# Two-layer relational graph convolution with residual and layer norm

A Trainium2 kernel in Tile, and a series of changes to it. Each change is traced through the code, then its result is given.

The edge list is cut into runs of `RUN` = 672 edges. `runs` handles 128 of them at once: it closes up the edges that are not self-loops on the Vector engine and scatters them into the DRAM buffer `FULL`, and `loops_of` scatters the self-loops' relations into `LREL`. `rows_of` reads `FULL` back and transposes it into the per-tile columns `src`, `key` and `rel`. `chunked` then walks `C` chunks of `K` = 10 tiles once per layer: it gathers source rows on the Pool queue, sums them by slot on TensorE with weighted one-hot matrices, applies the bases and adds the result per node group in a `ps_n` bank, which `finish` evacuates. The stages are Python generators advanced in turn, so the order of their `next` calls is the traced order, and dependencies derived from tile accesses place waits between engines and DMAs.

## The inputs

The reference program's inputs, by name, type and shape:

~~~text
x: float32 [50000, 128]
src: int32 [850000]
dst: int32 [850000]
edge_type_16: int32 [850000]
L0_gnn_basis1: float32 [8, 128, 128]
L0_gnn_w_comp1: float32 [16, 8]
L0_gnn_loop_w1: float32 [128, 128]
L0_gnn_bias1: float32 [128]
L0_gnn_basis2: float32 [8, 128, 128]
L0_gnn_w_comp2: float32 [16, 8]
L0_gnn_loop_w2: float32 [128, 128]
L0_gnn_bias2: float32 [128]
~~~

## The kernel

This version passes the check below. Parts that the changes do not touch are left out, as marked.

~~~python
from contextlib import ExitStack
import concourse.bass as bass
import concourse.tile as tile
from concourse import mybir
from concourse._compat import with_exitstack
from concourse.bass import ds
F32 = mybir.dt.float32
I32 = mybir.dt.int32
BF16 = mybir.dt.bfloat16
U8 = mybir.dt.uint8
U16 = mybir.dt.uint16
AF = mybir.ActivationFunctionType
OP = mybir.AluOpType
AX = mybir.AxisListType
PSUM = bass.MemoryType.PSUM
DRAM = bass.MemoryType.DRAM
P = 128
EPR = 850000
ROW = 10
WN = 12
K = P // WN
S = K * WN
RUN = 672
HALF = K // 2
LIVE = HALF * P
BITS = 6
LK = 64
LBITS = 10
FETCH = 2
AT = 8
PER = 5
Q = AT // 2
BANK = 512
WEIGHTS = AT * PER * 8
BITS_AT_ONCE = BANK - WEIGHTS
RING = 6
J = 4
NEAR = 128
BATCH = 4
LAG = BATCH + 2
EPS = 1e-5
def divisor(n, most):
    return max(d for d in range(1, most + 1) if n % d == 0)
@with_exitstack
def tile_rgcn_resnorm(
    ctx: ExitStack,
    tc: tile.TileContext,
    x: bass.AP,
    edges: bass.AP,
    row_last: bass.AP,
    basis1: bass.AP,
    w_comp1: bass.AP,
    loop_w1: bass.AP,
    bias1: bass.AP,
    basis2: bass.AP,
    w_comp2: bass.AP,
    loop_w2: bass.AP,
    bias2: bass.AP,
    out: bass.AP,
):
    nc = tc.nc
    N, D = x.shape
    NR, NB = w_comp1.shape
    E = edges.shape[1] // 3
    R, M = -(-E // RUN), E - N
    C = -(-M // (K * P))
    NG = -(-R // P)
    GN, NGR = J * P, -(-N // (J * P))
    T = P // NR // 2
    ROWS = list(range(0, 2 * C, P)) if 2 * C <= P else [0, *range(P - 8, 2 * C, P)]
    NP = NG * P * LIVE
    def needed(j):
        end = min(2 * C, ROWS[j + 1] if j + 1 < len(ROWS) else 2 * C) * LIVE
        return min(NG - 1, -(-(end + LIVE) * E // (M * RUN * P)) - 1) if j else 0
    assert D == P and N >= P and edges.shape[0] == 1 and AT * NR == P and PER * NB * WN <= BANK and 2 * K * NB + NB * NR + NR + 1 <= WEIGHTS and WN <= NR and K <= T * J and PER == HALF and S <= P and C >= 4 and M > 0 and N % C == 0 and N % J == 0 and J * D == BANK and C % BATCH == 1 and C > 4 * BATCH and RUN - LK // 2 == LIVE and 2 * C <= NG * P and N <= 1 << 16 and E % ROW == 0
    full, rest = divmod(N, P)
    U = divisor(full, 15)
    assert E < 1 << 24 and 2 * N < 1 << 24
    dram = ctx.enter_context(tc.tile_pool(name="dram", bufs=1, space=DRAM))
    H1 = dram.tile([N, D], F32, name="H1")
    FULL = dram.tile([2 * NP, 2], F32, name="FULL")
    NL = -(-(N + LK) // GN) * GN
    LREL = dram.tile([2 * NL, 1], I32, name="LREL")
    consts = ctx.enter_context(tc.tile_pool(name="consts", bufs=1))
    ps_c = ctx.enter_context(tc.tile_pool(name="ps_c", bufs=1, space=PSUM))
    col = consts.tile([P, P], F32, name="col")
    nc.gpsimd.iota(col, pattern=[[1, P]], base=0, channel_multiplier=0, allow_small_or_imprecise_dtypes=True)
    part = consts.tile([P, 1], F32, name="part")
    nc.gpsimd.iota(part, pattern=[[0, 1]], base=0, channel_multiplier=1, allow_small_or_imprecise_dtypes=True)
    ident = consts.tile([P, P], F32, name="ident")
    nc.vector.tensor_scalar(ident, col, part, None, op0=OP.is_equal)
    fixed = ps_c.tile([P, BANK], F32, name="fixed")
# ... lines 93 to 95 left out
    grid = of_rel[:, :WN]
    eps = consts.tile([P, 1], F32, name="eps")
    nc.vector.memset(eps, EPS)
    COMP, BASIS, LOOP, BIAS = [], [], [], []
    def weighed():
        for n, (basis, w_comp, loop_w, bias) in enumerate(
            ((basis1, w_comp1, loop_w1, bias1), (basis2, w_comp2, loop_w2, bias2))
        ):
            bs = consts.tile([P, NB, D], F32, name=f"basis{n}")
            nc.scalar.dma_start(bs, basis.rearrange("b i o -> i b o"))
            BASIS.append(bs)
            wc = consts.tile([P, NR, NB], F32, name=f"comp{n}")
            nc.scalar.dma_start(
                wc, bass.AP(tensor=w_comp.tensor, offset=w_comp.offset, ap=[[0, P], [NB, NR], [1, NB]])
            )
            COMP.append(wc)
            lw = consts.tile([P, D], F32, name=f"loop{n}")
            nc.scalar.dma_start(lw, loop_w)
            LOOP.append(lw)
            b = consts.tile([P, D], F32, name=f"bias{n}")
            nc.scalar.dma_start(b, bass.AP(tensor=bias.tensor, offset=bias.offset, ap=[[0, P], [1, D]]))
            BIAS.append(b)
    ps_a = ctx.enter_context(tc.tile_pool(name="ps_a", bufs=2, space=PSUM))
    ps_o = ctx.enter_context(tc.tile_pool(name="ps_o", bufs=3, space=PSUM))
    ps_n = ctx.enter_context(tc.tile_pool(name="ps_n", bufs=2, space=PSUM))
    def gather(to, of, idx):
        return nc.gpsimd.indirect_dma_start(
            out=to, out_offset=None, in_=of, in_offset=bass.IndirectOffsetOnAxis(ap=idx, axis=0)
        )
    def turned(h, m, sb):
        tp = ps_o.tile([P, BANK], F32, name="po")
        nc.tensor.transpose(tp[:, :m], h, ident[:m, :m])
        hT = sb.tile([P, P], F32, name="hT")
        nc.scalar.copy(hT[:, :m], tp[:, :m])
        return hT[:, :m]
    def column(j, first, ap):
        return bass.AP(tensor=edges.tensor, offset=edges.offset + j * E + first, ap=ap)
    rows = [consts.tile([P, D], F32, name=f"g{i}") for i in range(RING * PER)]
    src = consts.tile([P, 2 * C * HALF], I32, name="src")
    key = consts.tile([P, 2 * C * HALF], U8, name="key")
    rel = consts.tile([P, 2 * C * HALF], U8, name="rel")
    node4 = consts.tile([P, C], F32, name="node4")
    which = consts.tile([P, C, J], U8, name="which")
    col4 = consts.tile([P, P], F32, name="col4")
    nc.gpsimd.iota(col4, pattern=[[J, P]], base=0, channel_multiplier=0, allow_small_or_imprecise_dtypes=True)
    first_of = consts.tile([1, C], F32, name="first_of")
    apart_by = consts.tile([P, 1], F32, name="apart_by")
    bad = consts.tile([1, 1], I32, name="bad")
    squares = consts.tile([P, NG], F32, name="squares")
    odd = consts.tile([P, 1], F32, name="odd")
    picked = consts.tile([P, 5 * NG + len(ROWS) + 2], F32, name="picked")
    ones = consts.tile([P, P], F32, name="ones")
    place = consts.tile([P, RUN], F32, name="place")
    bit = fixed[:, WEIGHTS:].bitcast(I32)
    spread = [consts.tile([HALF, S], F32, name=f"spread{h}") for h in range(2)]
    within = consts.tile([P, 1], F32, name="within")
    odd_i = consts.tile([P, 1], I32, name="odd_i")
    nc.gpsimd.iota(odd_i, pattern=[[0, 1]], base=0, channel_multiplier=1)
    nc.vector.tensor_scalar(odd_i, odd_i, 1, None, op0=OP.bitwise_and)
    nc.vector.tensor_copy(odd, odd_i)
    nc.vector.tensor_scalar(apart_by, odd, float(NP), None, op0=OP.mult)
# ... lines 157 to 160 left out
    def set_up(pool):
        for h in range(2):
# ... lines 163 to 169 left out
            ahead = pool.tile([HALF, S], F32, name="ahead")
            nc.vector.tensor_scalar(ahead, spread[h], 0.0, None, op0=OP.is_ge)
            nc.vector.scalar_tensor_tensor(spread[h], spread[h], float(WN), ahead, op0=OP.is_lt, op1=OP.mult)
        later = pool.tile([HALF, 1], F32, name="later")
        nc.vector.tensor_scalar(later, part[:HALF], float(HALF), None, op0=OP.add)
        po = ps_o.tile([P, BANK], F32, name="po")
        nc.tensor.matmul(po[:S, :1], spread[0], part[:HALF], start=True, stop=False)
        nc.tensor.matmul(po[:S, :1], spread[1], later, start=False, stop=True)
        nc.vector.scalar_tensor_tensor(within[:S], po[:S, :1], float(-WN), part[:S], op0=OP.mult, op1=OP.add)
        yield
        none = pool.tile([P, NL // P], I32, name="none")
        nc.vector.memset(none, 0)
        for h in range(2):
            nc.sync.dma_start(LREL[h * NL : (h + 1) * NL].rearrange("(p k) o -> p (k o)", p=P), none)
        yield
    def read(j, to, first, step, length):
        whole = max(0, min(P, (E - length - first) // step + 1))
        at = j * E + first
        if whole:
            nc.sync.dma_start(
                to[:whole], bass.AP(tensor=edges.tensor, offset=edges.offset + at, ap=[[step, whole], [1, length]])
            )
        for row in range(whole, P):
            left = min(E - first - row * step, length)
            if left > 0:
                nc.sync.dma_start(
                    to[row : row + 1, :left],
                    bass.AP(tensor=edges.tensor, offset=edges.offset + at + row * step, ap=[[left, 1], [1, left]]),
                )
    def closed_up(word, low, last, bits, wanted=None):
        for b in range(bits):
            step = 1 << b
            end = last - step
            if wanted is not None:
                end = min(end, wanted + (1 << bits) - (2 << b))
            for a in range(0, end, BITS_AT_ONCE):
                k = min(BITS_AT_ONCE, end - a)
                nc.vector.tensor_scalar(
                    bit[:, :k], word[:, a + step : a + step + k], 1 << low + b, None, op0=OP.bitwise_and
                )
                moved = nc.vector.copy_predicated(word[:, a : a + k], bit[:, :k], word[:, a + step : a + step + k])
            yield moved
    def runs(g, pool, asked):
        r0 = g * P
        m = min(P, R - r0)
        word = pool.tile([P, RUN], I32, name="word")
        d_i = pool.tile([P, RUN + 1], I32, name="d_i")
        r_i = pool.tile([P, RUN], I32, name="r_i")
        ends = r0 * RUN + P * RUN + 1 > E
        if ends:
            nc.vector.memset(word, 0)
            nc.vector.memset(d_i, N)
            nc.vector.memset(r_i, 0)
        read(1, d_i, r0 * RUN, RUN, RUN + 1)
        read(0, word, r0 * RUN, RUN, RUN)
        read(2, r_i, r0 * RUN, RUN, RUN)
        s_i = pool.tile([P, RUN], I32, name="s_i")
        if ends:
            nc.vector.memset(s_i, 0)
        read(0, s_i, r0 * RUN, RUN, RUN)
        if g:
            yield
        halves = word.bitcast(U16).rearrange("p (e h) -> p e h", h=2)
        quarters = word.bitcast(U8).rearrange("p (e q) -> p e q", q=4)
        first = pool.tile([P, 1], F32, name="run_first")
        nc.vector.tensor_copy(first, d_i[:, 0:1])
        k_f = pool.tile([P, RUN], F32, name="k_f")
        nc.vector.tensor_scalar(k_f, d_i[:, :RUN], first, None, op0=OP.subtract)
        filled = nc.scalar.copy(quarters[:, :, 3], r_i)
        loop = pool.tile([P, RUN], F32, name="loop_f")
        nc.vector.tensor_tensor(loop, d_i[:, 1:], d_i[:, :RUN], op=OP.subtract)
        nc.vector.scalar_tensor_tensor(quarters[:, :, 2], loop, 0.0, k_f, op0=OP.is_equal, op1=OP.mult)
        loops = pool.tile([P, 1], F32, name="loops")
        nc.vector.tensor_tensor(loops, d_i[:, RUN:], d_i[:, 0:1], op=OP.subtract)
        taken = pool.tile([P, 1], F32, name="taken")
        if ends:
            nc.vector.tensor_scalar(taken, part, float(m - 1), float(RUN), op0=OP.is_lt, op1=OP.mult)
            some = pool.tile([P, 1], F32, name="some")
            nc.vector.tensor_scalar(
                some, part, float(m - 1), float(min(RUN, E - (r0 + m - 1) * RUN)), op0=OP.is_equal, op1=OP.mult
            )
            nc.vector.tensor_add(taken, taken, some)
            nc.vector.tensor_tensor(taken, taken, loops, op=OP.subtract)
        else:
            nc.vector.tensor_scalar(taken, loops, -1.0, float(RUN), op0=OP.mult, op1=OP.add)
        to = pool.tile([P, 1], F32, name="to")
        nc.vector.scalar_tensor_tensor(to, part, float(RUN), first, op0=OP.mult, op1=OP.subtract)
        nc.vector.tensor_scalar(to, to, float(r0 * RUN), 0.0, op0=OP.add, op1=OP.max)
        to_i = pool.tile([P, 1], I32, name="to_i")
        nc.vector.scalar_tensor_tensor(to_i, to, float(NP - LIVE), apart_by, op0=OP.min, op1=OP.add)
        full = pool.tile([P, LIVE, 2], F32, name="full")
        nc.vector.memset(full, 0.0)
        for h in range(2):
            nc.sync.dma_start(
                FULL[h * NP + r0 * LIVE : h * NP + (r0 + P) * LIVE].rearrange("(p e) w -> p e w", e=LIVE), full
            )
        yield filled
        yield from closed_up(word, 16, RUN, BITS)
        real = pool.tile([P, LIVE], F32, name="real")
        nc.vector.tensor_scalar(real, place[:, :LIVE], taken, None, op0=OP.is_lt)
        nc.vector.tensor_tensor(full[:, :, 0], halves[:, :LIVE, 0], real, op=OP.mult)
        both = pool.tile([P, LIVE], F32, name="both")
        nc.vector.scalar_tensor_tensor(
            both, quarters[:, :LIVE, 3], float(1 << 16), quarters[:, :LIVE, 2], op0=OP.mult, op1=OP.add
        )
        nc.vector.scalar_tensor_tensor(full[:, :, 1], both, first, real, op0=OP.add, op1=OP.mult)
        yield
        nc.gpsimd.indirect_dma_start(
            out=FULL,
            out_offset=bass.IndirectOffsetOnAxis(ap=to_i[:m], axis=0),
            in_=full[:m].rearrange("p e w -> p (e w)"),
            in_offset=None,
        )
        yield
        yield from loops_of(g, pool, m, d_i, k_f, r_i, loop, loops, asked)
        nc.vector.scalar_tensor_tensor(
            k_f, loop, 1.0, loop, op0=OP.mult, op1=OP.mult, accum_out=squares[:, g : g + 1]
# ... lines 287 to 298 left out
        nc.vector.tensor_scalar(
            picked[:, 5 * g + 2 : 5 * g + 3], loops, float((1 << BITS) - 1), None, op0=OP.is_le
        )
        before = [ROWS[j + 1] for j in range(len(ROWS) - 1) if needed(j) < g]
        nc.vector.tensor_scalar(
            picked[0:1, 5 * g + 3 : 5 * g + 4],
            d_i[0:1, 0:1],
            float(r0 * RUN - max(before, default=0) * LIVE),
            None,
            op0=OP.is_le,
        )
        yield
    def loops_of(g, pool, m, d_i, k_f, r_i, loop, loops, asked):
        word = pool.tile([P, RUN], I32, name="l_word")
        halves = word.bitcast(U16).rearrange("p (e h) -> p e h", h=2)
        nc.scalar.activation(halves[:, :, 0], r_i, AF.Identity, bias=1.0)
        nc.vector.tensor_tensor(k_f, place, k_f, op=OP.subtract)
        yield
        nc.vector.tensor_tensor(halves[:, :, 1], k_f, loop, op=OP.mult)
        yield
        yield from closed_up(word, 16, RUN, LBITS, LK)
        rel = pool.tile([P, LK], I32, name="l_rel")
        nc.vector.scalar_tensor_tensor(
            rel, col[:, :LK], loops, halves[:, :LK, 0], op0=OP.is_lt, op1=OP.mult
        )
        to = pool.tile([P, 1], I32, name="l_to")
        nc.vector.scalar_tensor_tensor(to, odd, float(NL), d_i[:, 0:1], op0=OP.mult, op1=OP.add)
        yield
        nc.vector.tensor_scalar(picked[0:1, 5 * g + 4 : 5 * g + 5], d_i[0:1, 0:1], float(asked()), None, op0=OP.is_ge)
        nc.gpsimd.indirect_dma_start(
            out=LREL,
            out_offset=bass.IndirectOffsetOnAxis(ap=to[:m], axis=0),
            in_=rel[:m],
            in_offset=None,
        )
        yield
    def rows_of(j, pool):
        r0 = ROWS[j]
        m = (ROWS[j + 1] if j + 1 < len(ROWS) else 2 * C) - r0
        parts = [pool.tile([P, LIVE, 2], F32, name=name) for name in ("full", "parts")]
        for h in range(2):
            nc.sync.dma_start(
                parts[h][:m],
                FULL[h * NP + r0 * LIVE : h * NP + (r0 + m) * LIVE].rearrange("(p e) w -> p e w", e=LIVE),
            )
        if j:
            yield
        srcf = pool.tile([P, LIVE], F32, name="both")
        nc.vector.tensor_tensor(srcf[:m], parts[0][:m, :, 0], parts[1][:m, :, 0], op=OP.add)
        node = pool.tile([P, RUN], I32, name="word")[:, :LIVE]
        nc.vector.tensor_tensor(node[:m], parts[0][:m, :, 1], parts[1][:m, :, 1], op=OP.add)
        halves = node.bitcast(U16).rearrange("p (e h) -> p e h", h=2)
        yield
        def put(of, to):
            at = to[:, r0 * HALF : (r0 + m) * HALF].rearrange("e (r k) -> e k r", k=HALF)
            for k0 in range(0, HALF, BANK // P):
                n = min(BANK // P, HALF - k0)
                tp = ps_a.tile([P, BANK], F32, name="pa")
                for k in range(n):
# ... lines 358 to 360 left out
                t = tp[:, : n * P].rearrange("e (k r) -> e k r", r=P)[:, :, :m]
                if to is src:
                    placed = nc.vector.tensor_scalar(at[:, k0 : k0 + n, :], t, float(N - 1), None, op0=OP.min)
                else:
# ... lines 365 to 367 left out
        begin = pool.tile([P, HALF], F32, name="begin")
        tiles = halves[:m, :, 0].rearrange("p (k e) -> p k e", e=P)
        nc.vector.tensor_copy(begin[:m], tiles[:, :, 0])
        keyf = pool.tile([P, RUN], I32, name="l_word").bitcast(F32)[:, :LIVE]
# ... lines 372 to 377 left out
        if (r0 + m) * LIVE > M:
            last = pool.tile([P, 1], F32, name="last")
# ... lines 380 to 382 left out
            beyond = pool.tile([P, LIVE], F32, name="real")
# ... lines 384 to 387 left out
        relf = pool.tile([P, LIVE], F32, name="relf")
# ... lines 389 to 393 left out
        po = ps_o.tile([P, BANK], F32, name="po")
        nc.tensor.transpose(po[:HALF, :m], begin[:m], ident[:m, :m])
        offs = pool.tile([HALF, P], F32, name="offs")
# ... lines 397 to 401 left out
        po = ps_o.tile([P, BANK], F32, name="po")
        for h in range(2):
            nc.tensor.matmul(po[:S, :cs], spread[h], half[:, :, h], start=h == 0, stop=h == 1)
        at_i = pool.tile([P, P // 2], I32, name="at_i")
        nc.vector.tensor_scalar(at_i[:S, :cs], po[:S, :cs], within[:S], None, op0=OP.add)
        j_i = pool.tile([P, P // 2], I32, name="j_i")
# ... lines 408 to 427 left out
    def count_up(pool):
        last = 5 * NG + len(ROWS)
        off = pool.tile([1, C], F32, name="off_all")
        even = pool.tile([1, C], F32, name="even")
# ... lines 432 to 449 left out
        pick = pool.tile([P, 2], F32, name="pick")
        nc.vector.tensor_reduce(pick[:, 0:1], squares, AX.X, OP.add)
        nc.vector.tensor_reduce(pick[:, 1:2], picked, AX.X, OP.add)
        total = ps_o.tile([P, BANK], F32, name="po")
        nc.tensor.matmul(total[:1, :2], ones[:, 0:1], pick, start=True, stop=True)
        off = pool.tile([1, 2], F32, name="off2")
# ... lines 456 to 460 left out
    def normed(t, k, m, to, sb):
        st = sb.tile([P, k, 6], F32, name="st")
        mv = sb.tile([P, k, 2], F32, name="mv")
        for j in range(k):
            nc.vector.bn_stats(st[:m, j, :], t[:, j, :])
            nc.vector.bn_aggr(mv[:m, j, :], st[:m, j, :])
        sd = sb.tile([P, k], F32, name="sd")
        nc.scalar.activation(sd[:m], mv[:m, :, 1], AF.Sqrt, bias=eps[:m])
        yield
        rs = sb.tile([P, k], F32, name="rs")
        nc.vector.reciprocal(rs[:m], sd[:m])
        nm = sb.tile([P, k], F32, name="nm")
        nc.vector.scalar_tensor_tensor(nm[:m], mv[:m, :, 0], -1.0, rs[:m], op0=OP.mult, op1=OP.mult)
        yield
        for j in range(k):
            nc.scalar.activation(to[:, j, :], t[:, j, :], AF.Identity, bias=nm[:m, j : j + 1], scale=rs[:m, j : j + 1])
    def chunked():
        with (
            tc.tile_pool(name="pr", bufs=1) as pr,
            tc.tile_pool(name="hp", bufs=2) as hp,
            tc.tile_pool(name="sb", bufs=3) as sb,
        ):
            def ks(c):
                return min(K, -(-M // P) - c * K)
            ALONE = C - BATCH - 1
            def nodes(g):
                return min(GN, N - g * GN) // J
            def first(g):
                return max(0, -(-(g * GN - NEAR) // (N // C)) - 1)
            def final(g):
                return min(C - 1, ((g + 1) * GN - 1 + NEAR) // (N // C))
            def of_group(of, g):
                return of[g * GN : g * GN + nodes(g) * J, :].rearrange("(p j) d -> p j d", j=J)
            def summed_over(kinds, k):
                terms = hp.tile([P, T * J, NB, NR], F32, name="terms", bufs=1)[:, :k]
                nc.vector.tensor_tensor(
                    terms,
                    kinds[:, :, None, :].to_broadcast([P, k, NB, NR]),
                    table[:, None, :, :].to_broadcast([P, k, NB, NR]),
                    op=OP.mult,
                )
                return terms
            def weights(c):
                k = ks(c) + (ks(c + 1) if c + 1 < C else 0)
                kinds = hp.tile([P, 2 * K, NR], BF16, name="kinds", bufs=1)[:, :k]
                nc.vector.tensor_tensor(
                    kinds,
                    of_rel[:, None, :NR].to_broadcast([P, k, NR]),
                    rel[:, c * K : c * K + k, None].to_broadcast([P, k, NR]),
                    op=OP.is_equal,
                )
                for at in range(0, k, K):
                    k1 = min(K, k - at)
                    terms = summed_over(kinds[:, at : at + k1], k1)
                    pm = fixed[:, at * NB : (at + K) * NB].rearrange("p (k b) -> p k b", b=NB)
                    nc.vector.tensor_reduce(pm[:, :k1], terms, AX.X, OP.add)
                    weighed_for[c + at // K] = pm
                    yield
            def loop_weights(g, n):
                few = min(T, NGR - g)
                which_rel = hp.tile([P, 2, T, J], I32, name="lrel", bufs=1)
# ... lines 522 to 531 left out
                both = hp.tile([P, 2, T * J, NR], BF16, name="both_kinds", bufs=1)
# ... lines 533 to 544 left out
                lw = hp.tile([P, T * J, NB], F32, name="lw")
                nc.vector.tensor_reduce(lw[:, : few * J], terms, AX.X, OP.add)
                yield lw.rearrange("p (t j) b -> p j t b", t=T)
            def from_itself(g, of, n):
                m = nodes(g)
                h = sb.tile([P, J, D], F32, name="h_own", bufs=1)
# ... lines 551 to 559 left out
                po = ps_o.tile([P, BANK], F32, name="po")
# ... lines 561 to 564 left out
                hT = sb.tile([P, J, P], F32, name="hT", bufs=2)
# ... lines 566 to 568 left out
                ls = sb.tile([P, J, D], F32, name="ls")
# ... lines 570 to 573 left out
                for j in range(J):
                    for b in range(0, NB, few):
                        hb = ps_o.tile([P, BANK], F32, name="po")
# ... lines 577 to 593 left out
            def slots(c, k, aT, n):
                for _ in range(NB):
                    yield
                ps = ps_o.tile([P, BANK], F32, name="po")
                for b in range(NB):
                    nc.tensor.matmul(
                        ps[: k * WN, :D], aT[:, b, : k * WN], BASIS[n][:, b, :], start=b == 0, stop=b == NB - 1
                    )
                yield spread_out(c, ps[:, :D])
            def spread_out(c, of):
                k = ks(c) * WN
                st = sb.tile([P, J, D], F32, name="slots", bufs=BATCH)
                nc.vector.tensor_tensor(
                    st[:k],
                    of[:k, None, :].to_broadcast([k, J, D]),
                    which[:k, c, :, None].to_broadcast([k, J, D]),
                    op=OP.mult,
                )
                return st
            def slots_of_batch(c, aT, st, n):
                for _ in range(2):
                    yield
                ps = ps_o.tile([P, BANK], F32, name="po")
# ... lines 617 to 620 left out
                by_slot = sb.tile([P, BATCH * S], F32, name="by_slot", bufs=1)
# ... lines 622 to 624 left out
                po = ps_o.tile([P, BANK], F32, name="po")
# ... lines 626 to 634 left out
            def masks_of(c):
                k, masks = ks(c) * WN, []
                for g in range(NGR):
                    if first(g) <= c <= final(g):
                        own = sb.tile([P, P], F32, name=f"own{g % 2}", bufs=2)
                        nc.vector.tensor_scalar(
                            own[:k], col4[:k], node4[:k, c : c + 1], float(-g * GN), op0=OP.subtract, op1=OP.is_equal
                        )
                        masks.append((g, own[:k]))
                return masks
            def to_nodes(c, n):
                k, ended = ks(c) * WN, []
                of = st.pop(c)
                for g, own in masks.pop(c):
                    m = nodes(g)
                    if c == first(g):
                        sums[g] = ps_n.tile([P, BANK], F32, name="pn")
                        if n:
                            xw = xws[g] = sb.tile([P, J, D], F32, name="xw", bufs=2)
                            nc.sync.dma_start(xw[:m], of_group(x, g))
                    nc.tensor.matmul(
                        sums[g],
                        own,
                        of[:k].rearrange("s j d -> s (j d)"),
                        start=c == first(g),
                        stop=c == final(g),
                    )
                    if c == first(g):
                        hT = hTs.pop(g)
                        for j in range(J):
                            nc.tensor.matmul(
                                sums[g][:m, j * D : (j + 1) * D], hT[:, j, :m], LOOP[n], start=False, stop=False
                            )
                    if c == final(g):
                        ended.append(g)
                return ended
            def finish(g, n):
                m = nodes(g)
                ls = lss.pop(g)[:m]
                nc.vector.tensor_tensor(ls, sums.pop(g)[:m].rearrange("p (j d) -> p j d", j=J), ls, op=OP.add)
                if n == 0:
                    yield
                    nc.scalar.activation(ls, ls, AF.Relu)
                    nc.sync.dma_start(of_group(H1, g), ls)
                else:
                    nc.vector.scalar_tensor_tensor(ls, ls, 0.0, xws.pop(g)[:m], op0=OP.max, op1=OP.add)
                    yield
                    yield from normed(ls, J, m, ls, sb)
                    nc.sync.dma_start(of_group(out, g), ls)
                yield
            def done(steps):
                for _ in steps:
                    pass
            loaded, stored = [0], [1]
            rest_of_set_up = set_up(pr)
            next(rest_of_set_up)
            first_runs = runs(0, pr, lambda: 0)
            filled = next(first_runs)
            for _ in range(BITS + 2):
                next(first_runs)
            first_rows = rows_of(0, pr)
            next(first_rows)
            placed = next(first_rows)
            beginning = ExitStack()
            beginning.enter_context(tc.issue_after(placed.ins))
            with tc.issue_after(filled.ins):
                weighed()
            done(rest_of_set_up)
            done(first_rows)
            ready = [0]
            def later_rows():
                g = 0
                for j in range(1, len(ROWS)):
                    while g < needed(j):
                        g += 1
                        yield from runs(g, pr, lambda: loaded[0])
                        stored[0] = g + 1
                    yield from rows_of(j, pr)
# ... lines 713 to 720 left out
            for n, of in enumerate((x, H1)):
                weighed_for = {}
                aTs, st, hots, masks, sums, lss, xws, hTs, lws, ending = {}, {}, {}, {}, {}, {}, {}, {}, [], []
                by = hp.tile([P, NB + 1, D], F32, name="by", bufs=1)
                def hot_of(c):
                    pm = weighed_for.pop(c)
                    own = hp.tile([P, K, WN], BF16, name="own")
                    nc.vector.tensor_tensor(
                        own[:, : ks(c)],
                        grid[:, None, :].to_broadcast([P, ks(c), WN]),
                        key[:, c * K : c * K + ks(c), None].to_broadcast([P, ks(c), WN]),
                        op=OP.is_equal,
                    )
                    hot = hp.tile([P, K, NB, WN], F32, name="hot", bufs=3)
                    nc.vector.tensor_tensor(
                        hot[:, : ks(c)],
                        pm[:, : ks(c), :, None].to_broadcast([P, ks(c), NB, WN]),
                        own[:, : ks(c), None, :].to_broadcast([P, ks(c), NB, WN]),
                        op=OP.mult,
                    )
                    return hot
                def sum_up(c):
                    at = c % BATCH * S
                    for st[c] in slots(c, ks(c), aTs[c // BATCH][:, :, at : at + S], n):
                        yield
                def added_in(c):
                    if c < ALONE + 2:
                        return [c - LAG] if c >= LAG else []
                    at = ALONE - BATCH + 2 * (c - ALONE - 2)
                    return [at, at + 1] if c < C else list(range(at, C))
                def own_of_all():
                    for g in range(NGR):
                        while now[0] < min(first(g) + LAG - 5, C - LAG - 2):
                            yield
                        if n == 0 and g % T == 0:
                            end = min(N, (g + T) * GN)
                            while stored[0] < min(NG, -(-(end + NEAR) * E // (N * RUN * P))):
                                next(coming)
                            loaded[0] = end
                        yield from from_itself(g, of, n)
                        made[0] = g + 1
                def add(c):
                    for g in to_nodes(c, n):
                        assert made[0] > g
                        ending.append(finish(g, n))
                def beside(t, c, owning, summing, weighing):
# ... lines 767 to 770 left out
                    if c < ALONE + 2:
                        if t in (1, 3, 6, 9):
                            next(summing, None)
                    elif 1 <= t <= 4:
                        for _ in range(NB // 4):
                            next(summing, None)
                        if t == 4:
                            done(summing)
                            if c == C - 1:
                                done(sum_up(c - 1))
                    if t in (2, 6, 9) and ending:
                        if next(ending[0], 0) == 0:
                            ending.pop(0)
                    if t == 8:
                        for one in added_in(c):
                            add(one)
                tiles = -(-M // P)
                def row_of(t):
                    turn, k = divmod(n * tiles + t, RING * PER)
                    return rows[k if turn % 2 == 0 else k // PER * PER + PER - 1 - k % PER]
                def fetch(some):
                    for t in some:
                        if t < tiles:
                            gather(row_of(t), of, src[:, t : t + 1])
                now, made = [0], [0]
                owning = own_of_all()
                for c in range(C):
                    now[0] = c
                    if n == 0 and c:
                        next(coming, None)
                        while ready[0] + 1 < len(ROWS) and 2 * min(C, c + FETCH + 5) > ROWS[ready[0] + 1]:
                            next(coming)
                    if c == 0:
                        fetch(range(RING * PER))
                        nc.vector.tensor_copy(table, COMP[n].rearrange("p r b -> p b r"))
                        weighing = weights(0)
                        done(weighing)
                        hots[0] = hot_of(0)
                        hots[1] = hot_of(1)
                        if n == 0:
                            done(first_runs)
                    if c % 2 == 0 and c + 2 < C:
                        weighing = weights(c + 2)
                    hot = hots.pop(c)
                    if c % BATCH == 0:
                        aTs[c // BATCH] = hp.tile([P, NB, BATCH * S], F32, name="aT")
                    aT, place_of = aTs[c // BATCH], c % BATCH * S
                    if c >= ALONE + 2:
                        if c == ALONE + 2:
                            done(summing)
                        summing = sum_up(c - 2)
                    elif c % BATCH == 0:
                        summing = slots_of_batch(c - BATCH, aTs[c // BATCH - 1], st, n) if c else iter(())
                    for k in range(0, K, PER):
                        m = min(PER, ks(c) - k)
                        if m > 0:
                            pa = ps_a.tile([P, BANK], F32, name="pa")
                        for i in range(PER):
# ... lines 829 to 836 left out
                            if i == m - 1:
                                at = c * K + k + RING * PER
                                fetch(range(at, at + PER))
                                nc.scalar.copy(
                                    aT[:, :, place_of + k * WN : place_of + (k + m) * WN].rearrange(
                                        "d b (i w) -> d i b w", w=WN
                                    ),
# ... lines 844 to 846 left out
                    if c + 2 < C:
                        hots[c + 2] = hot_of(c + 2)
                    for one in added_in(c + 1) if c + 1 < C else ():
                        masks[one] = masks_of(one)
                    if n == 0 and c == 3:
                        beginning.close()
                    if n == 0 and c == C - 1:
                        done(coming)
                        count_up(pr)
                done(owning)
                for one in added_in(C):
                    masks[one] = masks_of(one)
                    if one == C - 1:
                        done(sum_up(one))
                    add(one)
                for each in ending:
                    done(each)
            ordered.close()
    def summed():
        L1 = dram.tile([N, D], F32, name="L1")
        L2 = dram.tile([N, D], F32, name="L2")
        with tc.tile_pool(name="io", bufs=2) as io, tc.tile_pool(name="sbf", bufs=2) as sb:
            before = io.tile([P, P], F32, name="before", bufs=1)
            nc.vector.tensor_scalar(before, col, part, None, op0=OP.is_lt)
            def components(rl, p, n):
                hot = sb.tile([P, ROW, NR], F32, name="hot")
# ... lines 873 to 878 left out
                each = sb.tile([P, ROW, NB, NR], F32, name="each", bufs=1)
# ... lines 880 to 885 left out
                comp = sb.tile([P, ROW, NB], F32, name="comp")
                nc.vector.tensor_reduce(comp[:p], each[:p], AX.X, OP.add)
                return comp[:p]
            def load(of, n0, k, m, name):
                t = io.tile([P, U, D], F32, name=name)
                nc.sync.dma_start(t[:m, :k, :], of[ds(n0, k * m), :].rearrange("(j p) d -> p j d", p=m))
                return t
            def looped(h, n, L, m, n0):
                op = ps_n.tile([P, BANK], F32, name="pn")[:, :D]
                nc.tensor.matmul(op[:m], turned(h, m, sb), LOOP[n], start=True, stop=True)
                s = sb.tile([P, D], F32, name="sl")
                nc.vector.tensor_add(s[:m], op[:m], BIAS[n][:m])
                nc.sync.dma_start(L[ds(n0, m), :], s[:m])
            def hidden_looped(s, xt, m, n0):
                t = sb.tile([P, D], F32, name="tf")
                nc.scalar.activation(t[:m], s, AF.Relu)
                nc.sync.dma_start(H1[ds(n0, m), :], t[:m])
                looped(t[:m], 1, L2, m, n0)
            def norm(s, xt, m, n0):
                t = sb.tile([P, D], F32, name="tf")
                nc.vector.scalar_tensor_tensor(t[:m], s, 0.0, xt, op0=OP.max, op1=OP.add)
                for _ in normed(t[:m, None, :], 1, m, t[:m, None, :], sb):
                    pass
                nc.sync.dma_start(out[ds(n0, m), :], t[:m])
            def nodes(of, then, also=None):
                def body(n0, k, m):
                    ht = load(of, n0, k, m, "ht")
                    xt = load(also, n0, k, m, "xf") if also is not None else None
                    for j in range(k):
                        then(ht[:m, j, :], xt[:m, j, :] if xt is not None else None, m, n0 + j * m)
                with tc.For_i(0, full // U, 1) as i:
                    body(i * (U * P), U, P)
                if rest:
                    body(full * P, 1, rest)
            def added(h, n, L):
                def block(r0, p):
                    raw = io.tile([P, 3, ROW], I32, name="raw_f")
# ... lines 923 to 927 left out
                    sr = io.tile([P, ROW], I32, name="sr_f")
                    nc.vector.tensor_copy(sr[:p], raw[:p, 0, :])
                    to = io.tile([P, ROW], I32, name="to_f")
                    nc.vector.tensor_copy(to[:p], raw[:p, 1, :])
                    tf = io.tile([P, ROW], F32, name="tf_f")
                    nc.vector.tensor_copy(tf[:p], raw[:p, 1, :])
                    comp = components(raw[:p, 2, :], p, n)
                    for e in range(ROW):
                        g = sb.tile([P, D], F32, name="g_f")
                        gather(g[:p], h, sr[:p, e : e + 1])
                        gT = turned(g[:p], p, sb)
                        msg = sb.tile([P, D], F32, name="msg")
                        for b in range(NB):
                            if b % (BANK // D) == 0:
                                mb = ps_a.tile([P, BANK], F32, name="pa")
# ... lines 943 to 956 left out
                        tp = ps_o.tile([P, BANK], F32, name="po")
                        nc.tensor.transpose(tp[:p, :p], at.to_broadcast([p, p]), ident[:p, :p])
                        same = sb.tile([P, P], F32, name="same")
                        nc.vector.tensor_scalar(same[:p, :p], tp[:p, :p], at, None, op0=OP.is_equal)
                        scr = sb.tile([P, P], F32, name="scr_f")
                        nb = sb.tile([P, 1], F32, name="nb")
# ... lines 963 to 965 left out
                        late = sb.tile([P, 1], F32, name="late")
                        nc.vector.tensor_scalar(late[:p], nb[:p], 0.0, float(N), op0=OP.is_gt, op1=OP.mult)
                        write = sb.tile([P, 1], I32, name="write")
                        nc.vector.tensor_add(write[:p], late[:p], at)
                        op = ps_n.tile([P, BANK], F32, name="pn")[:, :D]
                        nc.tensor.matmul(op[:p], same[:p, :p], msg[:p], start=True, stop=True)
                        old = sb.tile([P, D], F32, name="old")
                        gather(old[:p], L, to[:p, e : e + 1])
                        new = sb.tile([P, D], F32, name="new")
# ... lines 975 to 996 left out
_BASIS = ["basis1", "w_comp1", "loop_w1", "bias1", "basis2", "w_comp2", "loop_w2", "bias2"]
def build(arrays):
    import concourse.bacc as _bacc
    nc = _bacc.Bacc("TRN2", target_bir_lowering=False, num_devices=1)
    args = [
        nc.dram_tensor(name, a.shape, mybir.dt.from_np(a.dtype), kind="ExternalInput").ap()
        for name, a in arrays.items()
    ]
    args.append(nc.dram_tensor("out_0_dram", arrays["in_x_dram"].shape, F32, kind="ExternalOutput").ap())
    with tile.TileContext(nc) as tc:
        tile_rgcn_resnorm(tc, *args)
    return nc
def laid_out(inputs):
    import numpy as np
    src, dst, rel = (np.asarray(inputs[k]).reshape(-1, EPR) for k in ("src", "dst", "edge_type_16"))
    arrays = {
        "x": np.asarray(inputs["x"]),
        "edges": np.concatenate([src, dst, rel], axis=1),
        "row_last": dst[:, -1],
    } | {k: np.asarray(inputs[f"L0_gnn_{k}"]) for k in _BASIS}
    return {f"in_{k}_dram": np.ascontiguousarray(a) for k, a in arrays.items()}
def kernel(**inputs):
    from concourse.bass_utils import run_bass_kernel_spmd as _run
    arrays = laid_out(inputs)
    nc = build(arrays)
    r = _run(nc, [arrays], core_ids=[0])
    return r.results[0]["out_0_dram"]
~~~

## The check

Each version is built for the chip and then run in the instruction-level simulator with its race detector on. The run must end, and the outputs must be finite and agree with the reference within bounds. A version can fail by a data race (a PSUM bank conflict among them), a semaphore race, a deadlock, NaN or inf, wrong values, a read of memory that it has not written, or a refusal by the build. The simulator fills memory that was never written with NaN and refuses most reads of bytes that still belong to an earlier tile. Tile gives a tile its slot at its first write; tiles of one tag take their slots in the order in which the code first writes them, while other ready work may be reordered; a deadlock over slots is found when the kernel is built.

## Change 1, to the kernel above

~~~diff
--- before.py
+++ after.py
@@ -38,6 +38,7 @@
 NEAR = 128
 BATCH = 4
 LAG = BATCH + 2
+FIRST = 16
 EPS = 1e-5
 def divisor(n, most):
     return max(d for d in range(1, most + 1) if n % d == 0)
@@ -67,7 +68,7 @@
     NG = -(-R // P)
     GN, NGR = J * P, -(-N // (J * P))
     T = P // NR // 2
-    ROWS = list(range(0, 2 * C, P)) if 2 * C <= P else [0, *range(P - 8, 2 * C, P)]
+    ROWS = list(range(0, 2 * C, P)) if 2 * C <= P else [0, FIRST, *range(P - 8, 2 * C, P)]
     NP = NG * P * LIVE
     def needed(j):
         end = min(2 * C, ROWS[j + 1] if j + 1 < len(ROWS) else 2 * C) * LIVE
@@ -96,6 +97,8 @@
     grid = of_rel[:, :WN]
     eps = consts.tile([P, 1], F32, name="eps")
     nc.vector.memset(eps, EPS)
+    warm = consts.tile([P, 1], F32, name="warm")
+    nc.scalar.copy(warm, eps)
     COMP, BASIS, LOOP, BIAS = [], [], [], []
     def weighed():
         for n, (basis, w_comp, loop_w, bias) in enumerate(
@@ -196,18 +199,19 @@
                     to[row : row + 1, :left],
                     bass.AP(tensor=edges.tensor, offset=edges.offset + at + row * step, ap=[[left, 1], [1, left]]),
                 )
-    def closed_up(word, low, last, bits, wanted=None):
+    def closed_up(word, low, last, bits, wanted=None, within=None):
         for b in range(bits):
             step = 1 << b
             end = last - step
             if wanted is not None:
                 end = min(end, wanted + (1 << bits) - (2 << b))
-            for a in range(0, end, BITS_AT_ONCE):
-                k = min(BITS_AT_ONCE, end - a)
+            mask, most = (bit, BITS_AT_ONCE) if within is None else (within, RUN)
+            for a in range(0, end, most):
+                k = min(most, end - a)
                 nc.vector.tensor_scalar(
-                    bit[:, :k], word[:, a + step : a + step + k], 1 << low + b, None, op0=OP.bitwise_and
+                    mask[:, :k], word[:, a + step : a + step + k], 1 << low + b, None, op0=OP.bitwise_and
                 )
-                moved = nc.vector.copy_predicated(word[:, a : a + k], bit[:, :k], word[:, a + step : a + step + k])
+                moved = nc.vector.copy_predicated(word[:, a : a + k], mask[:, :k], word[:, a + step : a + step + k])
             yield moved
     def runs(g, pool, asked):
         r0 = g * P
@@ -264,7 +268,9 @@
                 FULL[h * NP + r0 * LIVE : h * NP + (r0 + P) * LIVE].rearrange("(p e) w -> p e w", e=LIVE), full
             )
         yield filled
-        yield from closed_up(word, 16, RUN, BITS)
+        yield from closed_up(
+            word, 16, RUN, BITS, within=None if g else pool.tile([P, RUN], I32, name="l_word")
+        )
         real = pool.tile([P, LIVE], F32, name="real")
         nc.vector.tensor_scalar(real, place[:, :LIVE], taken, None, op0=OP.is_lt)
         nc.vector.tensor_tensor(full[:, :, 0], halves[:, :LIVE, 0], real, op=OP.mult)
@@ -276,8 +282,8 @@
         yield
         nc.gpsimd.indirect_dma_start(
             out=FULL,
-            out_offset=bass.IndirectOffsetOnAxis(ap=to_i[:m], axis=0),
-            in_=full[:m].rearrange("p e w -> p (e w)"),
+            out_offset=bass.IndirectOffsetOnAxis(ap=to_i, axis=0),
+            in_=full.rearrange("p e w -> p (e w)"),
             in_offset=None,
         )
         yield
@@ -671,13 +677,14 @@
             def finish(g, n):
                 m = nodes(g)
                 ls = lss.pop(g)[:m]
-                nc.vector.tensor_tensor(ls, sums.pop(g)[:m].rearrange("p (j d) -> p j d", j=J), ls, op=OP.add)
+                total = sums.pop(g)[:m].rearrange("p (j d) -> p j d", j=J)
+                nc.vector.tensor_tensor(total if n else ls, total, ls, op=OP.add)
                 if n == 0:
                     yield
                     nc.scalar.activation(ls, ls, AF.Relu)
                     nc.sync.dma_start(of_group(H1, g), ls)
                 else:
-                    nc.vector.scalar_tensor_tensor(ls, ls, 0.0, xws.pop(g)[:m], op0=OP.max, op1=OP.add)
+                    nc.vector.scalar_tensor_tensor(ls, total, 0.0, xws.pop(g)[:m], op0=OP.max, op1=OP.add)
                     yield
                     yield from normed(ls, J, m, ls, sb)
                     nc.sync.dma_start(of_group(out, g), ls)
~~~

The change splits the first block of `ROWS` at `FIRST`, adds `warm`, masks the first `closed_up` in `l_word`, scatters all rows into `FULL`, and sums in PSUM in the second layer's `finish`. Two things are to be checked: whether rows of `full` past `m` land only where `FULL` needs zeros, and whether `rows_of` fills `src`, `key` and `rel` before each chunk's reads.

With `E` = 850000, `R` is 1265 and `NG` is 10, so `m` is below `P` only for `g` = 9, where it is 113. Rows 113 to 127 of `d_i` keep the memset `N`, so `loops` is 0, `taken` is 0, `real` is 0, and `full` holds zeros there. Their `to` starts at 1265 * 672 - `N` = `M` + 80 and rises by 672 per row. `apart_by` alternates the halves, so within a half they lie 1344 apart at length `LIVE` = 640. Zeros land past the `M` real slots without overlap.

`ROWS` counts rows of `HALF` = 5 tiles each, so `rows_of(0, pr)`, with 16 of them, fills 80 columns. Chunks 0 and 1 read no column above 49. At chunk 2, 2 * 9 > 16, and from there the `while` loop keeps 10c + 70 columns filled. `fetch` and `weights(c + 2)` stop at 10c + 39, and `hot_of(c + 2)` at 10c + 29. Every write is traced before its read.

The mask in `l_word` is last read by the sixth step of `closed_up`, before `rows_of` and then `loops_of` write their own tiles of that tag. In `finish`, `scalar_tensor_tensor` reads `total`, where the second layer's sum was put.

Verdict: it passes the check.

Result: the version passed the check.

## Change 2, on top of change 1

~~~diff
--- before.py
+++ after.py
@@ -815,7 +815,8 @@
                         hots[0] = hot_of(0)
                         hots[1] = hot_of(1)
                         if n == 0:
-                            done(first_runs)
+                            for _ in range(LBITS + 3):
+                                next(first_runs)
                     if c % 2 == 0 and c + 2 < C:
                         weighing = weights(c + 2)
                     hot = hots.pop(c)
@@ -844,6 +845,8 @@
                             if i == m - 1:
                                 at = c * K + k + RING * PER
                                 fetch(range(at, at + PER))
+                                if n == 0 and c == 0 and k == 0:
+                                    done(first_runs)
                                 nc.scalar.copy(
                                     aT[:, :, place_of + k * WN : place_of + (k + m) * WN].rearrange(
                                         "d b (i w) -> d i b w", w=WN
~~~

The change advances `first_runs` by `LBITS + 3` steps before the first chunk's loop and finishes it after that chunk's first group of `PER` tiles. Two things are to be checked: whether those steps stop exactly ahead of the scatter into `LREL`, and whether nothing issued before `done(first_runs)` reads `LREL` or takes the `pr` slots that its remaining steps still use.

After `filled`, the `BITS + 2` = 8 earlier steps take six yields of `closed_up`, one after `full` is written and one after the scatter into `FULL`. The new `LBITS + 3` = 13 steps start in `loops_of`: one yield after `k_f`, one after `halves[:, :, 1]`, ten from `closed_up(word, 16, RUN, LBITS, LK)` and one after `to`. The generator then stands ahead of one write to `picked` and the scatter with `out=LREL`.

`done(first_runs)` sits under `i == m - 1` with `k == 0`; `m` is min(5, 10) = 5, so it runs once, in chunk 0. Until then `now[0]` is 0, and `own_of_all` yields while `now[0] < min(first(0) + LAG - 5, C - LAG - 2)`. `first(0)` is 0 and `C` exceeds 16, so that bound is 1, and `from_itself` cannot start the node groups that need `LREL`.

The printed lines advance `coming` under `if n == 0 and c`, in the last chunk's `done(coming)`, or in `own_of_all` past that loop, so not in this stretch of chunk 0. `set_up` and `rows_of(0, pr)` are finished, and `count_up(pr)` belongs to the last chunk. No `pr` tag gets a new tile meanwhile, so `to`, `rel`, `k_f` and `d_i` keep their slots.

Verdict: it passes the check.

Result: the version passed the check.

## Change 3, to the kernel above

~~~diff
--- before.py
+++ after.py
@@ -671,7 +671,8 @@
             def finish(g, n):
                 m = nodes(g)
                 ls = lss.pop(g)[:m]
-                nc.vector.tensor_tensor(ls, sums.pop(g)[:m].rearrange("p (j d) -> p j d", j=J), ls, op=OP.add)
+                total = sums.pop(g)[:m].rearrange("p (j d) -> p j d", j=J)
+                nc.vector.tensor_tensor(total if n else ls, total, ls, op=OP.add)
                 if n == 0:
                     yield
                     nc.scalar.activation(ls, ls, AF.Relu)
~~~

The change names the PSUM view in `finish` as `total` and writes its sum with `ls` into `total` in the second layer, and into `ls` in the first. Two things are to be checked: whether the operand that `scalar_tensor_tensor` reads in the second layer holds that sum, and whether the slot behind `total` stays held until its last access.

In `finish`, `sums.pop(g)` is the `ps_n` bank that `to_nodes` filled with the edge messages and the `LOOP[n]` product, and `lss.pop(g)` is the separate SBUF tile `ls`. The changed instruction writes to `total if n else ls`. For `n` = 0 that is `ls`, which the `AF.Relu` line reads, so `H1` is right. For `n` = 1 the sum goes to the PSUM bank and `ls` keeps its old content. The next instruction is unchanged: `nc.vector.scalar_tensor_tensor(ls, ls, 0.0, xws.pop(g)[:m], op0=OP.max, op1=OP.add)`. Its first input is `ls`, so it clips `ls` without the bank's part and adds `x`.

The slot behind `total` is held up to its last access, the `tensor_tensor` itself. The group's matmuls have ended at `stop=c == final(g)`, and the next tenant waits for the release, so no access is lost there.

No later line reads `total`. `normed` scales the incomplete `ls`, and `of_group(out, g)` receives it. Every second-layer term that was summed in the bank is missing from the output, which is finite but wrong.

Verdict: it gives wrong values.

Result: the version gave wrong values.

~~~text
output 0 (50000, 128): relative error 1.241e+00 (under 2e-2 is asked for); farthest at (12404, 59): -1.1724826097488403 for 6.59419059753418
~~~

## Change 4, on top of change 2

~~~diff
--- before.py
+++ after.py
@@ -333,8 +333,8 @@
         nc.vector.tensor_scalar(picked[0:1, 5 * g + 4 : 5 * g + 5], d_i[0:1, 0:1], float(asked()), None, op0=OP.is_ge)
         nc.gpsimd.indirect_dma_start(
             out=LREL,
-            out_offset=bass.IndirectOffsetOnAxis(ap=to[:m], axis=0),
-            in_=rel[:m],
+            out_offset=bass.IndirectOffsetOnAxis(ap=to, axis=0),
+            in_=rel,
             in_offset=None,
         )
         yield
~~~

The change makes the scatter into `LREL` use all partitions of `to` and `rel` instead of the first `m`. Two things are to be checked: whether the entries of `to` past `m` address rows inside `LREL` that hold no real relation, and whether the rows of `rel` past `m` are written and hold zeros.

`E` = 850000 gives `R` = 1265, so in group `g` = 9 `m` is min(128, 1265 - 1152) = 113. Run 1265 would begin at edge 850080, past `E`, so `read` leaves rows 113 to 127 of `d_i` at the memset `N`. `to` is `odd` * `NL` + `d_i[:, 0:1]`: the eight odd rows 113, 115, up to 127 all get `NL` + `N`, and the seven even rows 114 to 126 all get `N`. Since `NL` is at least `N` + `LK`, those entries lie inside `LREL`, and no node below `N` owns them. But each row writes `LK` = 64 consecutive entries, so within one DMA these rows write the same 64 entries eight times in one half and seven times in the other. Row 112, whose 64 entries start at its own first node, can reach those of the even half too, with zeros past its `loops`.

`rel` is written on all partitions; `loops` is `N` - `N` = 0 there, `col` < 0 is false, and the rows hold zeros.

The Trainium skill's page "DMA: Bandwidth & Descriptors" says that no semaphore wait can go between two writes of one DMA. Nothing orders these overlapping writes, so the scatter into `LREL` races with itself. All of them carry zeros, so a chip would store zeros in any order; the race detector's rule is what breaks.

Verdict: it fails with a data race.

Result: the version failed with a data race.

~~~text
RaceCondition: Single-core race (core 0)
WRITE(LREL_59) without proper synchronization with prior op WRITE(LREL_59) that updates DMASW3_49 to 6208, but this WRITE only waited on DMASW3_49 >= 6192. Both are SDMA packets (numbered per (queue, engine) ring, over the whole run, in the order their producers registered them): prior is packet #3103 on SWDGE queue 0 (qPoolDynamic) engine 12; current is packet #3105 on SWDGE queue 0 (qPoolDynamic) engine 12: same ring (engine 12), but no packet from #3103 up to (not including) #3105 carries DMB or WB, and a bit on the later packet itself orders nothing before it. Remedy: DMB or WB on the earl [cut]
[cut]
~~~
